# A change to a kernel

A Trainium2 kernel in raw Bass. Each change is traced through the code before it is run; then its result is given, and at the end why.

## The inputs

The reference program's inputs, by name, type and shape:

~~~text
x: float32 [2, 1024, 256]
ctx_1024: float32 [2, 77, 256]
mask_BxS2_bk0: bool [2, 77]
g_xattn: float32 [1]
g_ffn: float32 [1]
L0_xattn_W: float32 [256, 256]
L0_xattn_b: float32 [256]
L0_ffn_w_router: float32 [256, 8]
L0_ffn_fc1_w: float32 [8, 256, 512]
L0_ffn_fc2_w: float32 [8, 256, 256]
L0_ffn_gate_w: float32 [256, 512]
L0_ffn_up_w: float32 [256, 512]
L0_ffn_down_w: float32 [512, 256]
~~~

## The kernel

This version passes the check below. Parts that the changes do not touch are left out, as marked.

~~~python
import concourse.bass as bass
from concourse import mybir
from contextlib import ExitStack
F32 = mybir.dt.float32
F32R = mybir.dt.float32r
BF16 = mybir.dt.bfloat16
I32 = mybir.dt.int32
U8 = mybir.dt.uint8
ALU = mybir.AluOpType
ACT = mybir.ActivationFunctionType
X = mybir.AxisListType.X
P = 128
B, S, D = 2, 1024, 256
J = 77
E, I = 8, 256
F = 512
TOK = B * S
NT = TOK // P
TB = S // P
NG = 8
GT = NT // NG
GN = GT * P
K = D // P
FC = F // P
NS = 4
SN = TOK // NS
ST = SN // P
UNITS = NS * FC
REGION = TOK + P
PAD_ROW = E * REGION
ROW = D + 4
N_TILES = (2 * TOK + E * (P - 1)) // P
NOWHERE = 1.0e6
BIG = 1.0e30
EPS = 1e-5
SCH = 6
WCH = 3 * E
CHUNKS = SCH + WCH
SLOTS = 4
LOADS = 8
SMALL = 2 + K + K * E
NH = 2
HT = NT // NH
IN_A = 7
HELD = 3
U0 = UNITS - HELD
MID = tuple(IN_A + 2 * i for i in range(5))
LAST = tuple(range(CHUNKS - 3, CHUNKS))
LATER = {3: 1, 4: 1, 5: 1, 6: 1, 7: 1, 8: 2, 9: 2, 10: 3, 11: 3}
ORDER = list(range(SCH + 8)) + list(range(SCH + 12, CHUNKS)) + list(range(SCH + 8, SCH + 12))
def build(nc, x, ctx_t, ctx_in, mask, small, W_t, chunks, out):
    rows = nc.dram_tensor("rows", [PAD_ROW + P, ROW], F32).ap()
    parts = nc.dram_tensor("parts", [2 * TOK, D], F32).ap()
# ... lines 54 to 56 left out
    with ExitStack() as ctx:
        here = [16640]
        def at_byte(name, shape, dt, byte):
            return nc.alloc_sbuf_tensor_at(name, shape, dt, offset=byte)
        def sb(name, shape, dt=F32):
            n = 1
            for d in shape[1:]:
                n *= d
            n *= 2 if dt is BF16 else 1 if dt is U8 else 4
            h = at_byte(name, shape, dt, here[0])
            here[0] += (n + 31) // 32 * 32
            return h
        def sem(name):
            return ctx.enter_context(nc.semaphore(name))
# ... lines 71 to 77 left out
        acc = sb("acc", [P, NT, D])
# ... lines 79 to 92 left out
        xn = [at_byte(f"xn{i}", [P, GT, D], F32, a1 + 2048 * i) for i in range(2)]
        xt_hi = [at_byte(f"xt_hi{i}", [P, K, GN], F32R, a1 + 4096 + 2048 * i) for i in range(2)]
        xt_lo = [at_byte(f"xt_lo{i}", [P, K, GN], F32R, act_lo_at + 2048 * i) for i in range(2)]
        xp = [at_byte(f"xp{i}", [P, K, GN], F32, a1 + 8192 + 2048 * i) for i in range(2)]
        wt = at_byte("wt", [P, K, D], F32, a1 + 12288)
        wt_hi = at_byte("wt_hi", [P, K, D], F32R, act_hi_at)
        wt_lo = at_byte("wt_lo", [P, K, D], F32R, act_hi_at + 2048)
        y_raw = at_byte("y_raw", [J, B, D], F32, a1 + 14336)
        y_lo = at_byte("y_lo", [J, B, D], F32R, a1 + 14336)
        y_hi = at_byte("y_hi", [J, B, D], F32R, ew_hi_at + 6 * 2048)
        yT = at_byte("yT", [P, K, B * J], F32, a1 + 16384)
        yp = at_byte("yp", [P, K, B * J], F32, a1 + 17664)
# ... lines 105 to 126 left out
        before = sb("before", [P, P], BF16)
        sm = sb("sm", [P, SMALL])
        bcol = sm[:, 2:2 + K]
        wr_raw = sm[:, 2 + K:].rearrange("p (k e) -> p k e", e=E)
        wr = sb("wr", [P, K, 2 * E], F32R)
        tg = sb("tg", [P, 2])
        tgh = sb("tgh", [P, 2])
        half = sb("half", [P, GT * 2])
        st1 = sb("st1", [P, NT, 6])
        mv1 = sb("mv1", [P, NT, 2])
        nm1 = sb("nm1", [P, NT])
        ve1 = sb("ve1", [P, NT])
        rs1 = sb("rs1", [P, NT])
        st2 = sb("st2", [P, NT, 6])
        mv2 = sb("mv2", [P, NT, 2])
        nm2 = sb("nm2", [P, NT])
        ve2 = sb("ve2", [P, NT])
        rs2 = sb("rs2", [P, NT])
        nb2 = sb("nb2", [P, NT])
        s_max = sb("s_max", [P, NT])
        s_sum = sb("s_sum", [P, NT])
        s_inv = sb("s_inv", [P, NT])
        s_coef = sb("s_coef", [P, NT])
        pick = sb("pick", [P, NT, E], BF16)
        mx = sb("mx", [P, 2, NT])
        idx = sb("idx", [P, 2, NT])
        wsm = sb("wsm", [P, 4, NT])
        slotf = sb("slotf", [P, 2, HT])
        slot = sb("slot", [P, NH, 2, HT], I32)
# ... lines 156 to 175 left out
        assert here[0] <= 229376, here[0]
        bank = [ctx.enter_context(nc.psum_tensor(f"bank{i}", [P, 512], F32)) for i in range(8)]
        GU = ((bank[0], bank[1]), (bank[2], bank[3]))
        BD = ((bank[4], bank[7]), (bank[5], bank[6]), (bank[4], bank[7]), (bank[5], bank[6]))
        BP = (bank[1], bank[7])
        M_H, M_Y, M_A, M_X = (bank[0], bank[1]), (bank[4], bank[7]), bank[3], bank[2]
        names = """const_i const_c const_r const_m stats1 mean1 var_first pre1 rstd1 xn_ready yp_ps yp_r tanh_g tg_half mask_b wr_h wr_l
            xt_ps xt_h xt_l wt_h wt_l y_h y_l xp_ps xp sc_ps sc_in sc_max sc_exp eT_ps eT_h eT_l mt_ps s_inv coef resid stats2 mean2 pre2 pow2 rstd2 h_ready
            hT_ps ht_h ht_l lg_ps lg_read rt picked rank_ps placed wts low_expert w_sign w_tanh fields slots t_expm scattered pads tb tiles_known
            chunk_h chunk_lp chunk_lv gate_ps up_ps sil prod act_h act_l dn_ps dn_added
            xT_ps xT_h xT_l h1_ps m_sil m_prod aT_ps aT_h aT_l y2_ps y_sb dst_t dst_f w_f
            low_added done last_ps outs""".split()
        s = {n: sem(n) for n in names}
        x_in = [sem(f"x_in{g}") for g in range(NG)]
# ... lines 190 to 195 left out
        def after(eng, name, value):
            if not (isinstance(value, int) and value <= 0):
                eng.wait_ge(s[name], value)
        def bc_mid(ap, n):
            return ap.unsqueeze(1).broadcast_to([ap.shape[0], n, ap.shape[1]])
        def bc_last(ap, n):
            return ap.unsqueeze(2).broadcast_to([ap.shape[0], ap.shape[1], n])
        def at(t3, i):
            return t3[:, bass.ds(i, 1), :].rearrange("p a d -> p (a d)")
        def batch_of(g):
            return g // (NG // B)
        def chunk_bufs(i):
            c = ORDER[i]
            raw_, hi_, lo_ = (sw_raw, sw_hi, sw_lo) if c < SCH else (ew_raw, ew_hi, ew_lo)
            c = c if c < SCH else c - SCH
            return raw_[:, c, :], hi_[:, c, :], lo_[:, c, :]
        def by_pool(i):
            return i < IN_A or i in MID + LAST
        def chunks_at(slot_):
            return 1 if 1 <= slot_ <= IN_A else 0
        def cut_lo(eng, i):
            after(eng, "chunk_h", i + 1)
            raw_, hi_, lo_ = chunk_bufs(i)
            eng.tensor_tensor(out=lo_, in0=raw_, in1=hi_.bitcast(F32), op=ALU.subtract)\
                .then_inc(s["chunk_lp" if by_pool(i) else "chunk_lv"], 1)
        block = ctx.enter_context(nc.Block())
        @block.sync
        def _(sp):
            def load_x(g):
                b, t = g // (NG // B), GT * (g % (NG // B))
                sp.dma_start(acc[:, GT * g:GT * g + GT, :], x_v[b, :, t:t + GT, :]).then_inc(x_in[g], 16)
# ... lines 227 to 261 left out
            for g in range(NS - 1):
                after(sp, "done", g + 1)
                b, t = g // (NS // B), ST * (g % (NS // B))
                sp.dma_start(out_v[b, :, t:t + ST, :], acc[:, ST * g:ST * g + ST, :]).then_inc(s["outs"], 16)
            after(sp, "dn_added", TOK // P)
            sp.dma_start(out_v[B - 1, :, TB - 2:TB, :], acc[:, NT - 2:NT, :]).then_inc(s["outs"], 16)
            for p in range(SLOTS):
                sp.wait_ge(part_out[p], 16 * ((N_TILES + SLOTS - 1 - p) // SLOTS))
            after(sp, "outs", 16 * (NS + 1))
        @block.gpsimd
        def _(pool):
            pool.memset(ident[:], 0.0).then_inc(s["const_i"], 1)
            pool.memset(half[:], -0.5).then_inc(s["const_m"], 1)
            pool.wait_ge(s["const_i"], 1)
            pool.affine_select(out=ident[:], in_=ident[:], compare_op=ALU.not_equal, fill=1.0, base=0,
                               pattern=[[-1, P]], channel_multiplier=1).then_inc(s["const_i"], 1)
            pool.wait_ge(s["const_m"], 1)
            pre = {"1": 0, "2": 0}
            def rstd(which, sl, ve, mv, nm, rs):
                n = sl.stop - sl.start
                pool.tensor_scalar(ve[:, sl], mv[:, sl, 1], EPS, None, ALU.add).then_inc(s["pre" + which], 1)
                pool.tensor_scalar(nm[:, sl], mv[:, sl, 0], -1.0, None, ALU.mult).then_inc(s["pre" + which], 1)
                pre[which] += 2
                pool.wait_ge(s["pre" + which], pre[which])
                return pool.tensor_tensor(out=rs[:, sl], in0=ve[:, sl], in1=half[:, 0:n], op=ALU.pow)
            def rstd_first(g0, g1):
                pool.wait_ge(s["mean1"], g1)
                rstd("1", slice(GT * g0, GT * g1), ve1, mv1, nm1, rs1).then_inc(s["rstd1"], g1 - g0)
            def norm_first(g):
                after(pool, "rstd1", g + 1)
                after(pool, "xt_ps", g - 1)
                for j in range(GT):
                    i = GT * g + j
                    pool.tensor_scalar(xn[g % 2][:, j, :], acc[:, i, :], nm1[:, i:i + 1], rs1[:, i:i + 1],
                                       ALU.add, ALU.mult).then_inc(s["xn_ready"], 1)
            def rstd_second(g):
                pool.wait_ge(s["mean2"], g + 1)
                sl = slice(GT * g, GT * g + GT)
                rstd("2", sl, ve2, mv2, nm2, rs2).then_inc(s["pow2"], 1)
                pool.wait_ge(s["pow2"], g + 1)
                pool.tensor_tensor(out=nb2[:, sl], in0=nm2[:, sl], in1=rs2[:, sl], op=ALU.mult).then_inc(s["rstd2"], 1)
            after(pool, "var_first", 1)
            pool.tensor_tensor(out=rs1[:, 0:GT], in0=ve1[:, 0:GT], in1=half[:, 0:GT], op=ALU.pow).then_inc(s["rstd1"], 1)
            rstd_first(1, 2)
            pool.memset(ones[:], 1.0).then_inc(s["const_c"], 1)
            norm_first(1)
            pool.wait_ge(s["const_c"], 1)
            pool.affine_select(out=before[:], in_=ones[:], compare_op=ALU.is_gt, fill=0.0, base=0,
                               pattern=[[1, P]], channel_multiplier=-1).then_inc(s["const_c"], 1)
            for t_, step_, n_, base_, by_row in ((e_m8, 1, E, -E, 0), (e_reg, REGION, E, 0, 0),
                                                 (tix, 1, N_TILES, 0, 0), (e9, 1, E + 1, 0, 0),
                                                 (down3, -1, SLOTS, SLOTS - 1, 0)):
                pool.iota(t_[:], pattern=[[step_, n_]], base=base_, channel_multiplier=by_row,
                          allow_small_or_imprecise_dtypes=True).then_inc(s["const_c"], 1)
            pool.iota(hrows[:, :, D].rearrange("p (b t) -> p b t", b=B), pattern=[[S, B], [1, TB]], base=0,
                      channel_multiplier=TB, allow_small_or_imprecise_dtypes=True).then_inc(s["const_r"], 1)
            pool.memset(pad_rows[:, 0:D], 0.0).then_inc(s["const_r"], 1)
            pool.memset(pad_rows[:, D:D + 1], NOWHERE).then_inc(s["const_r"], 1)
            pool.memset(pad_rows[:, D + 1:ROW], 0.0).then_inc(s["const_r"], 3)
            def weight_fields(h):
                sl = slice(HT * h, HT * h + HT)
                after(pool, "tg_half", 2)
                after(pool, "w_tanh", h + 1)
                pool.tensor_scalar(hrows[:, sl, D + 2], wsm[:, 3, sl], tgh[:, 0:1], tgh[:, 0:1], ALU.mult, ALU.add)\
                    .then_inc(s["fields"], 1)
                pool.tensor_scalar(hrows[:, sl, D + 3], wsm[:, 3, sl], tgh[:, 1:2], None, ALU.mult)\
                    .then_inc(s["fields"], 1)
# ... lines 329 to 385 left out
        def _(a):
            a.dma_start(wt[:], W_t).then_inc(wt_in, 16)
            a.dma_start(yT[:], ctx_t).then_inc(yT_in, 16)
            a.dma_start(y_raw[:], ctx_in).then_inc(y_in, 16)
            def hi(out_, in_, name):
                return a.activation(out_, in_, ACT.Identity).then_inc(s[name], 1)
            def cut_hi(i):
                a.wait_ge(chunk_in[i // 2], 16)
                if i == IN_A:
                    after(a, "mt_ps", NG)
                if i == CHUNKS - 4:
                    after(a, "tiles_known", 3)
                hi(chunk_bufs(i)[1], chunk_bufs(i)[0], "chunk_h")
            a.wait_ge(small_in, 16)
            a.activation(tg[:], sm[:, 0:2], ACT.Tanh).then_inc(s["tanh_g"], 1)
            hi(wr[:, :, 0:E], wr_raw, "wr_h")
            a.wait_ge(wt_in, 16)
            hi(wt_hi[:], wt[:], "wt_h")
            def cut_context():
                a.wait_ge(y_in, 16)
                hi(y_hi[:], y_raw[:], "y_h")
            def context_relu():
                after(a, "yp_ps", 1)
                for o in range(K):
                    a.activation(yp[:, o, :], bank[7][:, o * B * J:(o + 1) * B * J], ACT.Relu, bias=bcol[:, o:o + 1])\
                        .then_inc(s["yp_r"], 1)
            def copy_xt(g):
                after(a, "xt_ps", g + 1)
                after(a, "xp_ps", K * (g - 1))
                hi(xt_hi[g % 2][:].rearrange("p k n -> p (k n)"), bank[0][:], "xt_h")
            def project_relu(g):
                after(a, "sc_ps", g - 1)
                for o in range(K):
                    after(a, "xp_ps", K * g + o + 1)
                    a.activation(xp[g % 2][:, o, :], BP[o][:, 0:GN], ACT.Relu, bias=bcol[:, o:o + 1])\
                        .then_inc(s["xp"], 1)
            def softmax_exp(g):
                after(a, "sc_max", g + 1)
                for j in range(GT):
                    i = GT * g + j
                    a.activation(s_in[g % 2][:, j, :], s_in[g % 2][:, j, :], ACT.Exp, bias=s_max[:, i:i + 1],
                                 accum_out=s_sum[:, i:i + 1]).then_inc(s["sc_exp"], 1)
            def copy_eT(g):
                after(a, "eT_ps", g + 1)
                after(a, "mt_ps", g - 1)
                hi(eT_hi[g % 2][:], bank[3][0:J, 0:GN], "eT_h")
            def norm_second(g):
                after(a, "rstd2", g + 1)
                for j in range(GT):
                    i = GT * g + j
                    a.activation(hrows[:, i, 0:D], acc[:, i, :], ACT.Identity, bias=nb2[:, i:i + 1],
                                 scale=rs2[:, i:i + 1]).then_inc(s["h_ready"], 1)
            def turn_h(g):
                after(a, "hT_ps", g + 1)
                hi(ht_hi[:, :, g * GN:(g + 1) * GN], bank[5][:].rearrange("p (k n) -> p k n", k=K), "ht_h")
            def silu(n):
                after(a, "gate_ps", n + 1)
                after(a, "act_l", n - 1)
                a.activation(act[:, n % 2, :], GU[n % 2][0][:], ACT.Silu).then_inc(s["sil"], 1)
            def silu_hi(n):
                after(a, "prod", n + 1)
                after(a, "dn_ps", n - 1)
                hi(act_hi[:, n % 2, :], act[:, n % 2, :], "act_h")
            def weight_tanh(h):
                sl = slice(HT * h, HT * h + HT)
                after(a, "wts", 3 * (h + 1))
                a.activation(wsm[:, 3, sl], wsm[:, 2, sl], ACT.Tanh).then_inc(s["w_tanh"], 1)
            done = 0
            copy_xt(0)
            context_relu()
            cut_context()
            for t in range(NG):
                if t > 3:
                    norm_second(t - 3)
                if 0 <= t - 1:
                    softmax_exp(t - 1)
                project_relu(t)
                if t <= 3:
                    copy_xt(t + 1)
                if 0 <= t - 1:
                    copy_eT(t - 1)
                if t == 3:
                    norm_second(0)
                if 4 <= t < NG - 1:
                    copy_xt(t + 1)
                if 0 <= t - 3:
                    turn_h(t - 3)
                for i in range(done, done + chunks_at(t)):
                    cut_hi(i)
                done += chunks_at(t)
            norm_second(NG - 3)
            turn_h(NG - 3)
# ... lines 478 to 500 left out
            def m_x(t, p):
                after(a, "xT_ps", t + 1)
                after(a, "h1_ps", t - 1)
                hi(m_xt_hi[:, p, :], M_X[:, 0:D], "xT_h")
            def m_silu(t, p):
                after(a, "h1_ps", t + 1)
                after(a, "aT_ps", t - 1)
                a.activation(act[:, p, 0:I], M_H[p][:, 0:I], ACT.Silu).then_inc(s["m_sil"], 1)
            def m_a(t, p):
                after(a, "aT_ps", t + 1)
                after(a, "y2_ps", t - 1)
                hi(act_hi[:, p, 0:I], M_A[:, 0:I], "aT_h")
            def m_y(t, p):
                after(a, "y2_ps", t + 1)
                after(a, "w_f", t + 1)
                if t >= SLOTS:
                    a.wait_ge(part_out[t % SLOTS], 16 * (t // SLOTS))
                a.activation(y_out[:, t % SLOTS, :], M_Y[p][:, 0:D], ACT.Identity, scale=w_t[:, t:t + 1])\
                    .then_inc(s["y_sb"], 1)
# ... lines 520 to 548 left out
        def _(v):
            TT, TS, STT = v.tensor_tensor, v.tensor_scalar, v.scalar_tensor_tensor
            def lo(out_, in_, hi_, name):
                return TT(out_, in_, hi_.bitcast(F32), ALU.subtract).then_inc(s[name], 1)
            def stats_first(g):
                v.wait_ge(x_in[g], 16)
                for j in range(GT):
                    v.bn_stats(st1[:, GT * g + j, :], acc[:, GT * g + j, :]).then_inc(s["stats1"], 1)
                v.wait_ge(s["stats1"], GT * g + GT)
                for j in range(GT):
                    ins = v.bn_aggr(mv1[:, GT * g + j, :], st1[:, GT * g + j, :])
                ins.then_inc(s["mean1"], 1)
            def softmax_in(g):
                after(v, "sc_ps", g + 1)
                after(v, "eT_ps", g - 1)
                TT(s_in[g % 2][:], bank[2][:, 0:GT * J].rearrange("p (t j) -> p t j", t=GT),
                   bc_mid(mbias[:, batch_of(g), :], GT), ALU.add).then_inc(s["sc_in"], 1)
                after(v, "sc_in", g + 1)
                v.tensor_reduce(s_max[:, GT * g:GT * g + GT], s_in[g % 2][:], X, ALU.max, negate=True)\
                    .then_inc(s["sc_max"], 1)
            def softmax_out(g):
                sl = slice(GT * g, GT * g + GT)
                after(v, "sc_exp", GT * (g + 1))
                v.reciprocal(s_inv[:, sl], s_sum[:, sl]).then_inc(s["s_inv"], 1)
                after(v, "s_inv", g + 1)
                TS(s_coef[:, sl], s_inv[:, sl], tg[:, 0:1], None, ALU.mult).then_inc(s["coef"], 1)
            def residual(g):
                after(v, "mt_ps", g + 1)
                after(v, "coef", g + 1)
                for j in range(GT):
                    i = GT * g + j
                    STT(out=acc[:, i, :], in0=bank[4][:, j * D:j * D + D], scalar=s_coef[:, i:i + 1], in1=acc[:, i, :],
                        op0=ALU.mult, op1=ALU.add).then_inc(s["resid"], 1)
            def stats_second(g):
                for j in range(GT):
                    after(v, "resid", GT * g + j + 1)
                    v.bn_stats(st2[:, GT * g + j, :], acc[:, GT * g + j, :]).then_inc(s["stats2"], 1)
                after(v, "stats2", GT * g + GT)
                for j in range(GT):
                    ins = v.bn_aggr(mv2[:, GT * g + j, :], st2[:, GT * g + j, :])
                ins.then_inc(s["mean2"], 1)
            def turn_x(g):
                after(v, "xt_h", g + 1)
                lo(xt_lo[g % 2][:].rearrange("p k n -> p (k n)"), bank[0][:],
                   xt_hi[g % 2][:].rearrange("p k n -> p (k n)"), "xt_l")
            def turn_e(g):
                after(v, "eT_h", g + 1)
                lo(eT_lo[g % 2][:], bank[3][0:J, 0:GN], eT_hi[g % 2][:], "eT_l")
            def turn_h(g):
                after(v, "ht_h", g + 1)
                sl = slice(g * GN, (g + 1) * GN)
                lo(ht_lo[:, :, sl], bank[5][:].rearrange("p (k n) -> p k n", k=K), ht_hi[:, :, sl], "ht_l")
            def product(n):
                after(v, "sil", n + 1)
                after(v, "up_ps", n + 1)
                TT(act[:, n % 2, :], act[:, n % 2, :], GU[n % 2][1][:], ALU.mult).then_inc(s["prod"], 1)
            def product_lo(n):
                after(v, "act_h", n + 1)
                after(v, "dn_ps", n - 1)
                lo(act_lo[:, n % 2, :], act[:, n % 2, :], act_hi[:, n % 2, :], "act_l")
            def add_down(g):
                after(v, "dn_ps", FC * g + FC if g < NS - 1 else 0)
                for j in range(ST):
                    i = ST * g + j
                    if g == NS - 1:
                        after(v, "last_ps", j // 2 + 1)
                    STT(out=acc[:, i, :], in0=BD[g][j // 2][:, (j % 2) * D:(j % 2) * D + D], scalar=tg[:, 1:2],
                        in1=acc[:, i, :], op0=ALU.mult, op1=ALU.add).then_inc(s["dn_added"], 1)
            stats_first(0)
            v.wait_ge(s["mean1"], 1)
            TS(ve1[:, 0:GT], mv1[:, 0:GT, 1], EPS, None, ALU.add).then_inc(s["var_first"], 1)
            after(v, "wt_h", 1)
            lo(wt_lo[:], wt[:], wt_hi[:], "wt_l")
            v.wait_ge(s["rstd1"], 1)
            for j in range(GT):
                TS(xn[0][:, j, :], acc[:, j, :], mv1[:, j, 0:1], rs1[:, j:j + 1], ALU.subtract, ALU.mult)\
                    .then_inc(s["xn_ready"], 1)
            stats_first(1)
            turn_x(0)
            stats_first(2)
            stats_first(3)
            v.wait_ge(mask_in, 16)
            TS(mbias[:], mrow[:], -BIG, None, ALU.mult).then_inc(s["mask_b"], 1)
            after(v, "wr_h", 1)
            lo(wr[:, :, E:2 * E], wr_raw, wr[:, :, 0:E], "wr_l")
            after(v, "tanh_g", 1)
            TS(tgh[:, 0:1], tg[:, 1:2], 0.5, None, ALU.mult).then_inc(s["tg_half"], 1)
            TS(tgh[:, 1:2], tg[:, 1:2], -1.0 / TOK, None, ALU.mult).then_inc(s["tg_half"], 1)
            n = {"rt": 0, "tb": 0}
            def then(ins, name="rt"):
                ins.then_inc(s[name], 1)
                n[name] += 1
                v.wait_ge(s[name], n[name])
            def read_logits(h):
                after(v, "lg_ps", (NG // NH) * (h + 1))
                lp = bank[6][:, HT * h * 2 * E:HT * (h + 1) * 2 * E].rearrange("p (t e) -> p t e", e=2 * E)
                v.tensor_copy(lgx[:], lp).then_inc(s["lg_read"], 1)
            def top(h, k):
                sl = slice(HT * h, HT * h + HT)
                then(v.tensor_reduce(mx[:, k, sl], lg[:], X, ALU.max))
                then(TT(qa[:], lg[:], bc_last(mx[:, k, sl], E), ALU.is_equal))
                then(TT(qa[:], qa[:], bc_mid(e_m8[:], HT), ALU.mult))
                then(v.tensor_reduce(idx[:, k, sl], qa[:], X, ALU.min))
                then(TT(oh[:, k], bc_mid(e_m8[:], HT), bc_last(idx[:, k, sl], E), ALU.is_equal))
            def first_choice(h):
                after(v, "lg_read", h + 1)
                then(TT(lg[:], lgx[:, :, 0:E], lgx[:, :, E:2 * E], ALU.add))
                top(h, 0)
            def second_choice(h):
                sl = slice(HT * h, HT * h + HT)
                then(STT(out=lg[:], in0=oh[:, 0], scalar=-BIG, in1=lg[:], op0=ALU.mult, op1=ALU.add))
                top(h, 1)
                TT(pick[:, sl, :], oh[:, 0], oh[:, 1], ALU.add).then_inc(s["picked"], 1)
            def weigh(h):
                sl = slice(HT * h, HT * h + HT)
                after(v, "picked", h + 1)
                TT(wsm[:, 0, sl], idx[:, 0, sl], idx[:, 1, sl], ALU.is_lt).then_inc(s["wts"], 1)
                TT(wsm[:, 1, sl], mx[:, 0, sl], mx[:, 1, sl], ALU.subtract).then_inc(s["wts"], 1)
                TT(hrows[:, sl, D + 1], idx[:, 0, sl], idx[:, 1, sl], ALU.min).then_inc(s["low_expert"], 1)
                after(v, "wts", 3 * h + 2)
                STT(out=wsm[:, 2, sl], in0=wsm[:, 0, sl], scalar=-0.5, in1=wsm[:, 1, sl], op0=ALU.add, op1=ALU.mult)\
                    .then_inc(s["wts"], 1)
            def slots(h, ps):
                after(v, "rank_ps", h + 1)
                rk = ps[:, 0:HT * E].rearrange("p (t e) -> p t e", e=E)
                TT(place[:], rk, bc_mid(e_reg[:], HT), ALU.add).then_inc(s["placed"], 1)
                after(v, "placed", h + 1)
                then(TT(q[:].rearrange("p k t e -> p k (t e)"), oh[:].rearrange("p k t e -> p k (t e)"),
                        bc_mid(place[:].rearrange("p t e -> p (t e)"), 2), ALU.mult))
                then(v.tensor_reduce(slotf[:], q[:], X, ALU.add))
                v.tensor_copy(slot[:, h], slotf[:]).then_inc(s["slots"], 1)
            def cut_later(u):
                mine = [i for i in range(IN_A, CHUNKS) if i not in MID + LAST]
                first = sum(m for w, m in LATER.items() if w < u)
                for i in mine[first:first + LATER.get(u, 0)]:
                    cut_lo(v, i)
                    after(v, "chunk_lv", mine.index(i) + 1)
            after(v, "y_h", 1)
            lo(y_lo[:], y_raw[:], y_hi[:], "y_l")
            after(v, "mask_b", 1)
            turn_x(1)
            for t in range(1, NG):
                softmax_in(t - 1)
                if 2 <= t:
                    residual(t - 2)
                if 0 <= t - 2:
                    stats_second(t - 2)
                if t == 1:
                    stats_first(4)
                if t == NG - 1:
                    after(v, "const_c", 7)
                    read_logits(0)
                softmax_out(t - 1)
                if t == 1:
                    stats_first(5)
                if t == 4:
                    stats_first(7)
                if t <= 2:
                    turn_x(t + 1)
                if t == NG - 1:
                    first_choice(0)
                turn_e(t - 1)
                if t == 3:
                    stats_first(6)
                if 3 <= t < NG - 1:
                    turn_x(t + 1)
                if 0 <= t - 3:
                    turn_h(t - 3)
            softmax_in(NG - 1)
            second_choice(0)
            weigh(0)
            turn_e(NG - 1)
            turn_h(NG - 3)
# ... lines 722 to 793 left out
            def m_x(t, p):
                after(v, "xT_h", t + 1)
                lo(m_xt_lo[:, p, :], M_X[:, 0:D], m_xt_hi[:, p, :], "xT_l")
            def m_dst(t):
                i = t % LOADS
                v.wait_ge(tile_in[i], 16 * (t // LOADS + 1))
                after(v, "t_expm", 1)
                TS(dst_tmp[:, t:t + 1], hrows[:, i, D + 1:D + 2], t_expm[:, t:t + 1], float(TOK),
                   ALU.not_equal, ALU.mult).then_inc(s["dst_t"], 1)
                after(v, "dst_t", t + 1)
                TT(dst[:, t:t + 1], dst_tmp[:, t:t + 1], hrows[:, i, D:D + 1], ALU.add).then_inc(s["dst_f"], 1)
                STT(out=w_t[:, t:t + 1], in0=dst_tmp[:, t:t + 1], scalar=hrows[:, i, D + 3:D + 4],
                    in1=hrows[:, i, D + 2:D + 3], op0=ALU.mult, op1=ALU.add).then_inc(s["w_f"], 1)
            def m_prod(t, p):
                after(v, "m_sil", t + 1)
                TT(act[:, p, 0:I], act[:, p, 0:I], M_H[p][:, I:2 * I], ALU.mult).then_inc(s["m_prod"], 1)
            def m_a(t, p):
                after(v, "aT_h", t + 1)
                lo(act_lo[:, p, 0:I], M_A[:, 0:I], act_hi[:, p, 0:I], "aT_l")
# ... lines 813 to 832 left out
            def add_low(g):
                sl = slice(ST * g, ST * g + ST)
                v.wait_ge(low_in[g], 16)
                after(v, "dn_added", ST * min(g + 1, NS - 1))
                TT(acc[:, sl, :], acc[:, sl, :], low_buf[:, sl, :], ALU.add).then_inc(s["low_added"], 1)
            def add_high(g):
                sl = slice(ST * g, ST * g + ST)
                v.wait_ge(high_in[g], 16)
                after(v, "low_added", g + 1)
                TT(acc[:, sl, :], acc[:, sl, :], high_buf[:, sl, :], ALU.add).then_inc(s["done"], 1)
# ... lines 843 to 859 left out
        def _(pe):
            both = lambda h, l, *ix: (h[ix], l[ix])
            full_ = slice(None)
            def mm3(ps, lhs, rhs, n, first=True, last=True, lone=True):
                i, total, ins = 0, 3 * n, None
                for k in range(n):
                    (lh, ll), (rh, rl) = lhs(k), rhs(k)
                    for a, b in ((lh, rh), (lh, rl), (ll, rh)):
                        ins = pe.matmul(ps, a, b, start=first and i == 0, stop=last and i == total - 1,
                                        skip_group_check=not lone)
                        i += 1
                return ins
            def project_context():
                pe.wait_ge(wt_in, 16)
                pe.wait_ge(yT_in, 16)
                for o in range(K):
                    for k in range(K):
                        ins = pe.matmul(bank[7][:, o * B * J:(o + 1) * B * J], wt[:, k, o * P:o * P + P], yT[:, k, :],
                                        start=k == 0, stop=k == K - 1)
                ins.then_inc(s["yp_ps"], 1)
            def turn_x(g):
                after(pe, "xn_ready", GT * (g + 1))
                after(pe, "xt_l", g)
                for k in range(K):
                    for j in range(GT):
                        ins = pe.transpose(bank[0][:, k * GN + j * P:k * GN + j * P + P],
                                           xn[g % 2][:, j, k * P:(k + 1) * P], ident[:])
                ins.then_inc(s["xt_ps"], 1)
            def project(g):
                after(pe, "wt_l", 1)
                after(pe, "xt_l", g + 1)
                after(pe, "xp", K * g)
                for o in range(K):
                    mm3(BP[o][:, 0:GN], lambda k: both(wt_hi, wt_lo, full_, k, slice(o * P, o * P + P)),
                        lambda k: both(xt_hi[g % 2], xt_lo[g % 2], full_, k, full_), K).then_inc(s["xp_ps"], 1)
            def scores(g):
                after(pe, "xp", K * (g + 1))
                after(pe, "sc_in", g)
                b = batch_of(g)
                for j in range(GT):
                    for k in range(K):
                        ins = pe.matmul(bank[2][:, j * J:(j + 1) * J], xp[g % 2][:, k, j * P:j * P + P],
                                        yp[:, k, b * J:(b + 1) * J], start=k == 0, stop=k == K - 1)
                ins.then_inc(s["sc_ps"], 1)
            def turn_e(g):
                after(pe, "sc_exp", GT * (g + 1))
                after(pe, "eT_l", g)
                for j in range(GT):
                    ins = pe.transpose(bank[3][0:J, j * P:(j + 1) * P], s_in[g % 2][:, j, :], ident[:])
                ins.then_inc(s["eT_ps"], 1)
            def matched(g):
                after(pe, "y_l", 1)
                after(pe, "eT_l", g + 1)
                after(pe, "resid", GT * g)
                b = batch_of(g)
                for j in range(GT):
                    ins = mm3(bank[4][:, j * D:j * D + D],
                              lambda k: both(eT_hi[g % 2], eT_lo[g % 2], full_, slice(j * P, j * P + P)),
                              lambda k: both(y_hi, y_lo, full_, b, full_), 1)
                ins.then_inc(s["mt_ps"], 1)
            def turn_h(g):
                after(pe, "h_ready", GT * (g + 1))
                after(pe, "ht_l", g)
                for k in range(K):
                    for j in range(GT):
                        ins = pe.transpose(bank[5][:, k * GN + j * P:k * GN + j * P + P],
                                           hrows[:, GT * g + j, k * P:(k + 1) * P], ident[:])
                ins.then_inc(s["hT_ps"], 1)
            def router(g):
                after(pe, "ht_l", g + 1)
                for j in range(GT):
                    i = GT * g + j
                    at_ = i * 2 * E
                    for k in range(K):
                        pe.matmul(bank[6][:, at_:at_ + 2 * E], ht_hi[:, k, i * P:(i + 1) * P], wr[:, k, :],
                                  start=k == 0, stop=False, skip_group_check=True)
                        ins = pe.matmul(bank[6][:, at_:at_ + E], ht_lo[:, k, i * P:(i + 1) * P], wr[:, k, 0:E],
                                        start=False, stop=k == K - 1, skip_group_check=True)
                ins.then_inc(s["lg_ps"], 1)
            def rank_in_tile(h, ps):
                here_ = HT * h
                pe.matmul(ps[:, 0:HT * E], before[:], pick[:, here_:here_ + HT, :].rearrange("p t e -> p (t e)"),
                          start=True, stop=False, skip_group_check=True)
            def rank_past(h, ps, j):
                t0, t1 = max(0, j + 1 - HT * h), HT + 1 if h == NH - 1 else HT
                return pe.matmul(ps[:, t0 * E:t1 * E].rearrange("p (t e) -> p t e", e=E), ones[:],
                                 bc_mid(pick[:, j, :], t1 - t0), start=False, stop=t1 == t0 + 1, skip_group_check=True)
            def rank_first(ps):
                after(pe, "picked", 1)
                rank_in_tile(0, ps)
                for j in range(HT - 1):
                    ins = rank_past(0, ps, j)
                ins.then_inc(s["rank_ps"], 1)
            def shared_in(ps, n, c, name):
                g, f = n // FC, n % FC
                mm3(ps[:], lambda k: both(sw_hi, sw_lo, full_, c + k, slice(f * P, f * P + P)),
                    lambda k: both(ht_hi, ht_lo, full_, k, slice(g * SN, (g + 1) * SN)), K).then_inc(s[name], 1)
            def gate(n):
                after(pe, "ht_l", (SN // GN) * (n // FC + 1))
                after(pe, "chunk_lp", 4)
                after(pe, "prod", n - 1)
                shared_in(GU[n % 2][0], n, 0, "gate_ps")
            def up(n):
                shared_in(GU[n % 2][1], n, 2, "up_ps")
            def gate_up(n):
                gate(n)
                up(n)
# ... lines 967 to 1003 left out
            def down_may_write(g, f):
                if f == 0 and g == 1:
                    after(pe, "tb", 1)
                elif f == 0:
                    after(pe, "dn_added", ST * (g - 1))
# ... lines 1009 to 1019 left out
                        ins.then_inc(s["last_ps"], 1)
                if n < UNITS - 1:
                    ins.then_inc(s["dn_ps"], 1)
            after(pe, "const_i", 2)
            for _ in range(14):
                pe.matmul(bank[2][:, 0:P], ident[:], ident[:], start=True, stop=True)
            turn_x(0)
            project_context()
            for t in range(NG):
                if t == 4:
                    after(pe, "wr_l", 1)
                if 0 <= t - 1:
                    scores(t - 1)
                if t == 0:
                    after(pe, "yp_r", K)
                if 2 <= t:
                    matched(t - 2)
                if t == 4:
                    turn_h(0)
                if t == NG - 1:
                    router(t - 4)
                project(t)
                if t + 1 < NG:
                    turn_x(t + 1)
                if 4 <= t:
                    turn_h(t - 3)
                if 0 <= t - 1:
                    turn_e(t - 1)
                if 0 <= t - 4 and t < NG - 1:
                    router(t - 4)
            gate(0)
            scores(NG - 1)
            matched(NG - 2)
            turn_h(NG - 3)
            up(0)
# ... lines 1055 to 1074 left out
            def m_turn_x(t, p):
                i = t % LOADS
                pe.wait_ge(tile_in[i], 16 * (t // LOADS + 1))
                after(pe, "xT_l", t)
                for k in range(K):
                    ins = pe.transpose(M_X[:, k * P:(k + 1) * P], hrows[:, i, k * P:(k + 1) * P], ident[:])
                ins.then_inc(s["xT_ps"], 1)
            def expert_of(t):
                return nc.values_load(t_w[0:1, bass.ds(t, 1)], engines=(mybir.EngineType.PE,), min_val=0,
                                      max_val=E - 1, skip_runtime_bounds_check_because="t_w is held to 0..E-1")
            def weights(e, c, lo_, hi_):
                return tuple(at(w, 3 * e + c)[:, lo_:hi_] for w in (ew_hi, ew_lo))
            def m_up(t, p, e):
                after(pe, "xT_l", t + 1)
                after(pe, "m_prod", t - 1)
                mm3(M_H[p][:], lambda k: both(m_xt_hi, m_xt_lo, full_, p, slice(k * P, k * P + P)),
                    lambda k: weights(e, k, 0, 512), K).then_inc(s["h1_ps"], 1)
            def m_turn_a(t, p):
                after(pe, "m_prod", t + 1)
                after(pe, "aT_l", t)
                for k in range(K):
                    ins = pe.transpose(M_A[:, k * P:(k + 1) * P], act[:, p, k * P:(k + 1) * P], ident[:])
                ins.then_inc(s["aT_ps"], 1)
            def m_down(t, p, e):
                after(pe, "aT_l", t + 1)
                after(pe, "y_sb", t - 1)
                mm3(M_Y[p][:, 0:D], lambda k: both(act_hi, act_lo, full_, p, slice(k * P, k * P + P)),
                    lambda k: weights(e, 2, k * D, k * D + D), K).then_inc(s["y2_ps"], 1)
# ... lines 1103 to 1146 left out
def kernel(**inputs):
# ... lines 1148 to 1172 left out
    args = [nc.dram_tensor(name, a.shape, _mybir.dt.from_np(a.dtype), kind="ExternalInput").ap()
            for name, a in arrays.items()]
    args.append(nc.dram_tensor("out_0", (2, 1024, 256), _mybir.dt.float32, kind="ExternalOutput").ap())
# ... lines 1176 to 1179 left out
~~~

## The check

Each version is built for the chip and then run in the instruction-level simulator with its race detector on. The run must end, and the outputs must be finite and agree with the reference within bounds. A version can fail by a data race, a semaphore race, a deadlock, NaN or inf, wrong values, a read of memory that it has not written, or a refusal by the build. The simulator fills memory that was never written with NaN and refuses most reads of bytes that still belong to an earlier tile. The race detector takes semaphore waits and drains, with what follows from them, as order. Queue order serves between TensorE's matmuls and transposes, except in the row-tile case below; on another engine it does not order a compute instruction's write after an earlier compute instruction's read, whatever the distance. It also counts as data races, when nothing orders them, two engines on one PSUM bank and 32-partition quadrant, reads included; two matmuls from different row tiles of one tiling mode into one bank and quadrant; and two Pool instructions in which different Q7 cores both read or both write the same 16 partitions, the cores being counted from each operand's start partition. A wait on an engine's compute instruction covers its earlier compute instructions. Most reads of SBUF or PSUM bytes last written under another tensor's name are refused, padding included.

## Change 1, to the kernel above

~~~diff
--- before.py
+++ after.py
@@ -134,7 +134,6 @@
         half = sb("half", [P, GT * 2])
         st1 = sb("st1", [P, NT, 6])
         mv1 = sb("mv1", [P, NT, 2])
-        nm1 = sb("nm1", [P, NT])
         ve1 = sb("ve1", [P, NT])
         rs1 = sb("rs1", [P, NT])
         st2 = sb("st2", [P, NT, 6])
@@ -146,7 +145,6 @@
         s_max = sb("s_max", [P, NT])
         s_sum = sb("s_sum", [P, NT])
         s_inv = sb("s_inv", [P, NT])
-        s_coef = sb("s_coef", [P, NT])
         pick = sb("pick", [P, NT, E], BF16)
         mx = sb("mx", [P, 2, NT])
         idx = sb("idx", [P, 2, NT])
@@ -179,8 +177,8 @@
         BD = ((bank[4], bank[7]), (bank[5], bank[6]), (bank[4], bank[7]), (bank[5], bank[6]))
         BP = (bank[1], bank[7])
         M_H, M_Y, M_A, M_X = (bank[0], bank[1]), (bank[4], bank[7]), bank[3], bank[2]
-        names = """const_i const_c const_r const_m stats1 mean1 var_first pre1 rstd1 xn_ready yp_ps yp_r tanh_g tg_half mask_b wr_h wr_l
-            xt_ps xt_h xt_l wt_h wt_l y_h y_l xp_ps xp sc_ps sc_in sc_max sc_exp eT_ps eT_h eT_l mt_ps s_inv coef resid stats2 mean2 pre2 pow2 rstd2 h_ready
+        names = """const_i const_c const_r const_m neg2 stats1 mean1 var_first pre1 rstd1 xn_ready yp_ps yp_r tanh_g tg_half mask_b wr_h wr_l
+            xt_ps xt_h xt_l wt_h wt_l y_h y_l xp_ps xp sc_ps sc_in sc_max sc_exp eT_ps eT_h eT_l mt_ps s_inv resid stats2 mean2 pre2 pow2 rstd2 h_ready
             hT_ps ht_h ht_l lg_ps lg_read rt picked rank_ps placed wts low_expert w_sign w_tanh fields slots t_expm scattered pads tb tiles_known
             chunk_h chunk_lp chunk_lv gate_ps up_ps sil prod act_h act_l dn_ps dn_added
             xT_ps xT_h xT_l h1_ps m_sil m_prod aT_ps aT_h aT_l y2_ps y_sb dst_t dst_f w_f
@@ -280,25 +278,27 @@
             def rstd(which, sl, ve, mv, nm, rs):
                 n = sl.stop - sl.start
                 pool.tensor_scalar(ve[:, sl], mv[:, sl, 1], EPS, None, ALU.add).then_inc(s["pre" + which], 1)
-                pool.tensor_scalar(nm[:, sl], mv[:, sl, 0], -1.0, None, ALU.mult).then_inc(s["pre" + which], 1)
-                pre[which] += 2
+                pre[which] += 1
+                if nm is not None:
+                    pool.tensor_scalar(nm[:, sl], mv[:, sl, 0], -1.0, None, ALU.mult).then_inc(s["neg2"], 1)
                 pool.wait_ge(s["pre" + which], pre[which])
                 return pool.tensor_tensor(out=rs[:, sl], in0=ve[:, sl], in1=half[:, 0:n], op=ALU.pow)
             def rstd_first(g0, g1):
                 pool.wait_ge(s["mean1"], g1)
-                rstd("1", slice(GT * g0, GT * g1), ve1, mv1, nm1, rs1).then_inc(s["rstd1"], g1 - g0)
+                rstd("1", slice(GT * g0, GT * g1), ve1, mv1, None, rs1).then_inc(s["rstd1"], g1 - g0)
             def norm_first(g):
                 after(pool, "rstd1", g + 1)
                 after(pool, "xt_ps", g - 1)
                 for j in range(GT):
                     i = GT * g + j
-                    pool.tensor_scalar(xn[g % 2][:, j, :], acc[:, i, :], nm1[:, i:i + 1], rs1[:, i:i + 1],
-                                       ALU.add, ALU.mult).then_inc(s["xn_ready"], 1)
+                    pool.tensor_scalar(xn[g % 2][:, j, :], acc[:, i, :], mv1[:, i, 0:1], rs1[:, i:i + 1],
+                                       ALU.subtract, ALU.mult).then_inc(s["xn_ready"], 1)
             def rstd_second(g):
                 pool.wait_ge(s["mean2"], g + 1)
                 sl = slice(GT * g, GT * g + GT)
                 rstd("2", sl, ve2, mv2, nm2, rs2).then_inc(s["pow2"], 1)
                 pool.wait_ge(s["pow2"], g + 1)
+                pool.wait_ge(s["neg2"], g + 1)
                 pool.tensor_tensor(out=nb2[:, sl], in0=nm2[:, sl], in1=rs2[:, sl], op=ALU.mult).then_inc(s["rstd2"], 1)
             after(pool, "var_first", 1)
             pool.tensor_tensor(out=rs1[:, 0:GT], in0=ve1[:, 0:GT], in1=half[:, 0:GT], op=ALU.pow).then_inc(s["rstd1"], 1)
@@ -403,11 +403,12 @@
             hi(wt_hi[:], wt[:], "wt_h")
             def cut_context():
                 a.wait_ge(y_in, 16)
-                hi(y_hi[:], y_raw[:], "y_h")
+                after(a, "tanh_g", 1)
+                a.activation(y_hi[:], y_raw[:], ACT.Identity, scale=tg[0:J, 0:1]).then_inc(s["y_h"], 1)
             def context_relu():
                 after(a, "yp_ps", 1)
                 for o in range(K):
-                    a.activation(yp[:, o, :], bank[7][:, o * B * J:(o + 1) * B * J], ACT.Relu, bias=bcol[:, o:o + 1])\
+                    a.activation(yp[:, o, :], bank[5][:, o * B * J:(o + 1) * B * J], ACT.Relu, bias=bcol[:, o:o + 1])\
                         .then_inc(s["yp_r"], 1)
             def copy_xt(g):
                 after(a, "xt_ps", g + 1)
@@ -457,6 +458,8 @@
             for t in range(NG):
                 if t > 3:
                     norm_second(t - 3)
+                if t == 4:
+                    turn_h(0)
                 if 0 <= t - 1:
                     softmax_exp(t - 1)
                 project_relu(t)
@@ -468,7 +471,7 @@
                     norm_second(0)
                 if 4 <= t < NG - 1:
                     copy_xt(t + 1)
-                if 0 <= t - 3:
+                if 0 <= t - 4:
                     turn_h(t - 3)
                 for i in range(done, done + chunks_at(t)):
                     cut_hi(i)
@@ -570,14 +573,12 @@
                 sl = slice(GT * g, GT * g + GT)
                 after(v, "sc_exp", GT * (g + 1))
                 v.reciprocal(s_inv[:, sl], s_sum[:, sl]).then_inc(s["s_inv"], 1)
-                after(v, "s_inv", g + 1)
-                TS(s_coef[:, sl], s_inv[:, sl], tg[:, 0:1], None, ALU.mult).then_inc(s["coef"], 1)
             def residual(g):
                 after(v, "mt_ps", g + 1)
-                after(v, "coef", g + 1)
+                after(v, "s_inv", g + 1)
                 for j in range(GT):
                     i = GT * g + j
-                    STT(out=acc[:, i, :], in0=bank[4][:, j * D:j * D + D], scalar=s_coef[:, i:i + 1], in1=acc[:, i, :],
+                    STT(out=acc[:, i, :], in0=bank[4][:, j * D:j * D + D], scalar=s_inv[:, i:i + 1], in1=acc[:, i, :],
                         op0=ALU.mult, op1=ALU.add).then_inc(s["resid"], 1)
             def stats_second(g):
                 for j in range(GT):
@@ -617,16 +618,15 @@
             stats_first(0)
             v.wait_ge(s["mean1"], 1)
             TS(ve1[:, 0:GT], mv1[:, 0:GT, 1], EPS, None, ALU.add).then_inc(s["var_first"], 1)
-            after(v, "wt_h", 1)
-            lo(wt_lo[:], wt[:], wt_hi[:], "wt_l")
+            stats_first(1)
             v.wait_ge(s["rstd1"], 1)
             for j in range(GT):
                 TS(xn[0][:, j, :], acc[:, j, :], mv1[:, j, 0:1], rs1[:, j:j + 1], ALU.subtract, ALU.mult)\
                     .then_inc(s["xn_ready"], 1)
-            stats_first(1)
+            after(v, "wt_h", 1)
+            lo(wt_lo[:], wt[:], wt_hi[:], "wt_l")
             turn_x(0)
             stats_first(2)
-            stats_first(3)
             v.wait_ge(mask_in, 16)
             TS(mbias[:], mrow[:], -BIG, None, ALU.mult).then_inc(s["mask_b"], 1)
             after(v, "wr_h", 1)
@@ -634,6 +634,7 @@
             after(v, "tanh_g", 1)
             TS(tgh[:, 0:1], tg[:, 1:2], 0.5, None, ALU.mult).then_inc(s["tg_half"], 1)
             TS(tgh[:, 1:2], tg[:, 1:2], -1.0 / TOK, None, ALU.mult).then_inc(s["tg_half"], 1)
+            stats_first(3)
             n = {"rt": 0, "tb": 0}
             def then(ins, name="rt"):
                 ins.then_inc(s[name], 1)
@@ -683,36 +684,39 @@
                 for i in mine[first:first + LATER.get(u, 0)]:
                     cut_lo(v, i)
                     after(v, "chunk_lv", mine.index(i) + 1)
-            after(v, "y_h", 1)
-            lo(y_lo[:], y_raw[:], y_hi[:], "y_l")
+            turn_x(1)
             after(v, "mask_b", 1)
-            turn_x(1)
             for t in range(1, NG):
                 softmax_in(t - 1)
                 if 2 <= t:
                     residual(t - 2)
                 if 0 <= t - 2:
                     stats_second(t - 2)
+                if t == 4:
+                    turn_h(0)
                 if t == 1:
+                    after(v, "y_h", 1)
+                    STT(out=y_lo[:], in0=y_raw[:], scalar=tg[0:J, 0:1], in1=y_hi[:].bitcast(F32), op0=ALU.mult,
+                        op1=ALU.subtract).then_inc(s["y_l"], 1)
                     stats_first(4)
                 if t == NG - 1:
                     after(v, "const_c", 7)
                     read_logits(0)
                 softmax_out(t - 1)
-                if t == 1:
+                if t == 2:
                     stats_first(5)
-                if t == 4:
-                    stats_first(7)
                 if t <= 2:
                     turn_x(t + 1)
                 if t == NG - 1:
                     first_choice(0)
                 turn_e(t - 1)
+                if 3 <= t < NG - 1:
+                    turn_x(t + 1)
                 if t == 3:
                     stats_first(6)
-                if 3 <= t < NG - 1:
-                    turn_x(t + 1)
-                if 0 <= t - 3:
+                if t == 4:
+                    stats_first(7)
+                if 0 <= t - 4:
                     turn_h(t - 3)
             softmax_in(NG - 1)
             second_choice(0)
@@ -874,7 +878,7 @@
                 pe.wait_ge(yT_in, 16)
                 for o in range(K):
                     for k in range(K):
-                        ins = pe.matmul(bank[7][:, o * B * J:(o + 1) * B * J], wt[:, k, o * P:o * P + P], yT[:, k, :],
+                        ins = pe.matmul(bank[5][:, o * B * J:(o + 1) * B * J], wt[:, k, o * P:o * P + P], yT[:, k, :],
                                         start=k == 0, stop=k == K - 1)
                 ins.then_inc(s["yp_ps"], 1)
             def turn_x(g):
@@ -887,13 +891,20 @@
                 ins.then_inc(s["xt_ps"], 1)
             def project(g):
                 after(pe, "wt_l", 1)
-                after(pe, "xt_l", g + 1)
+                after(pe, "xt_h", g + 1)
                 after(pe, "xp", K * g)
-                for o in range(K):
-                    mm3(BP[o][:, 0:GN], lambda k: both(wt_hi, wt_lo, full_, k, slice(o * P, o * P + P)),
-                        lambda k: both(xt_hi[g % 2], xt_lo[g % 2], full_, k, full_), K).then_inc(s["xp_ps"], 1)
+                for i, (w_, x_) in enumerate(((wt_hi, xt_hi), (wt_lo, xt_hi), (wt_hi, xt_lo))):
+                    if i == 2:
+                        after(pe, "xt_l", g + 1)
+                    for o in range(K):
+                        for k in range(K):
+                            ins = pe.matmul(BP[o][:, 0:GN], w_[:, k, o * P:o * P + P], x_[g % 2][:, k, :],
+                                            start=i == 0 and k == 0, stop=i == 2 and k == K - 1, skip_group_check=True)
+                        if i == 2:
+                            ins.then_inc(s["xp_ps"], 1)
             def scores(g):
                 after(pe, "xp", K * (g + 1))
+                after(pe, "yp_r", K)
                 after(pe, "sc_in", g)
                 b = batch_of(g)
                 for j in range(GT):
@@ -919,6 +930,7 @@
                 ins.then_inc(s["mt_ps"], 1)
             def turn_h(g):
                 after(pe, "h_ready", GT * (g + 1))
+                after(pe, "yp_r", K)
                 after(pe, "ht_l", g)
                 for k in range(K):
                     for j in range(GT):
@@ -1023,15 +1035,11 @@
             after(pe, "const_i", 2)
             for _ in range(14):
                 pe.matmul(bank[2][:, 0:P], ident[:], ident[:], start=True, stop=True)
+            project_context()
             turn_x(0)
-            project_context()
             for t in range(NG):
-                if t == 4:
-                    after(pe, "wr_l", 1)
                 if 0 <= t - 1:
                     scores(t - 1)
-                if t == 0:
-                    after(pe, "yp_r", K)
                 if 2 <= t:
                     matched(t - 2)
                 if t == 4:
@@ -1041,10 +1049,14 @@
                 project(t)
                 if t + 1 < NG:
                     turn_x(t + 1)
+                if 0 <= t - 1 < 4:
+                    turn_e(t - 1)
                 if 4 <= t:
                     turn_h(t - 3)
-                if 0 <= t - 1:
+                if 4 <= t - 1:
                     turn_e(t - 1)
+                if t == 4:
+                    after(pe, "wr_l", 1)
                 if 0 <= t - 4 and t < NG - 1:
                     router(t - 4)
             gate(0)
~~~

### Trace

1. Hunks in diff order.
- `nm1` and `s_coef` leave SBUF. Later `sb` addresses move down.
- `names`: `neg2` arrives, `coef` goes.
- `rstd`: `pre` counts one per call. The negated mean is made only for `nm2`, counted on `neg2`.
- `norm_first`: reads `mv1[:, i, 0:1]` with subtract.
- `cut_context`: `y_hi` is scaled by `tg[0:J, 0:1]`.
- `context_relu`, `project_context`: bank 7 becomes bank 5.
- ScalarE loop: `turn_h(0)` moves to the front of trip 4.
- `softmax_out`, `residual`: `s_inv` replaces `s_coef`.
- VectorE prologue: `stats_first(1)` now stands ahead of the `xn[0]` writes, `wt_lo` after them, `stats_first(3)` later.
- VectorE loop: `y_lo`, `stats_first(5..7)`, `turn_x`, `turn_h(0)` move.
- TensorE `project`: hi terms first, `xt_l` waited late. `scores` and `turn_h` gain `yp_r`.
- TensorE order: `project_context` before `turn_x(0)`; `turn_e` earlier for trips 1 to 4; `wr_l` later.

2. Space and names. SBUF use only shrinks, by two tensors of 16 floats per partition. No printed line still names `nm1`, `s_coef` or `coef`.

3. `rstd`. For which "1", `pre1` rises by 1 and the wait is for that count, so `ve` is written before the pow. For which "2", the call for g increments `pre2` and `neg2` once each; `rstd_second(g)` waits `neg2` at g+1 before reading `nm2`. Trips 0, 3 and 7 give 1, 4 and 8 if groups are called in order. That holds on the counts.

4. `norm_first(1)` reads `mv1` on Pool. Pool waited `mean1` at 2 in `rstd_first(1, 2)`, and that increment sits on the last `bn_aggr` of the group. The means are ordered. A `[P, 1]` fp32 scalar pair is already the form VectorE uses for `xn[0]`.

5. Context scaling. `tg` is written by ScalarE with `tanh_g`, and `after(a, "tanh_g", 1)` stands before the read. VectorE waits `tanh_g` in its prologue and `y_h` before the `y_lo` instruction. `y_lo` is `y_raw * tg - y_hi`, the remainder of the same product, so hi plus lo gives the gated context. `residual` then multiplies by `s_inv` alone: the same algebra. `residual(0)` at t=2 waits `s_inv` 1, made by `softmax_out(0)` at t=1.

6. Bank 5. `project_context` writes two column groups in turn, each finished before the next start flag, so clearing the bits harms nothing. ScalarE reads after `yp_ps`. The next TensorE writer there is `turn_h(0)`, which waits `yp_r` K. Bank 7 is then touched first by `project(0)`, with no earlier reader. The conflict question closes on `after(pe, "yp_r", K)`.

7. `project` order. Banks 1 and 7 each get start at i=0, k=0 and stop at i=2, k=1, with 6 matmuls per bank. Interleaving is over different banks, so no start clears another's bits; the PSUM page of the Trainium skill puts the zero region at one bank by quadrants. `xp_ps` gets K increments per g, in order o=0, 1, so `project_relu` waiting `K*g+o+1` reads finished sums. `copy_xt(g)` waits `xp_ps` at `K*(g-1)`, after all reads of the slot by group g-2. `xt_lo` follows through `xt_h`. Closed.

8. The moved `stats_first(1)`. Who raises `xn_ready`? VectorE does, twice, for `xn[0]`; Pool does, twice per group, in `norm_first(g)`. TensorE's `turn_x(0)` waits `after(pe, "xn_ready", GT * (g + 1))`, that is 2. Can Pool's two increments for group 1 arrive before VectorE's two?
 - Old order on VectorE: `xn[0]` writes, then `stats_first(1)`. Pool's `pool.wait_ge(s["mean1"], g1)` with g1=2 thus covered the `xn[0]` instructions, since a wait on an engine's compute instruction covers its earlier compute instructions.
 - New order on VectorE: `stats_first(0)`, `ve1`, `stats_first(1)`, wait `rstd1` 1, `xn[0]` j=0, j=1. `mean1` reaches 2 ahead of both writes.

9. Pool's path, by hand. It waits `var_first` 1, then does the pow of group 0 (`rstd1` 1), waits `mean1` 2, adds eps, waits `pre1` 1, does the pow (`rstd1` 2), runs the `ones` memset, then `norm_first(1)`. There it waits `rstd1` 2, its own count. `after(pool, "xt_ps", g - 1)` has value 0 and emits nothing. The two `tensor_scalar` instructions increment `xn_ready`. None of these waits is on anything VectorE does after `stats_first(1)`.

10. Is there another edge? VectorE's `xn[0]` waits `rstd1` at 1, which orders Pool before VectorE, not the reverse. No Pool wait in this stretch is on TensorE or ScalarE. So Pool's increments 1 and 2 and VectorE's are unordered, and the value 2 can be reached by two of Pool's, or one from each. TensorE would then transpose `xn[0]` while VectorE may not have written it. Timing may usually favour VectorE, as it has only two instructions left, but no wait makes it so. This is a wait that different increments can meet. The later waits of 4, 6 and so on need all earlier increments and do not share this fault at group 1.

11. Deadlock check of the remaining order. ScalarE trip 4 runs `norm_second(1)`, then `turn_h(0)` waiting `hT_ps` 1; TensorE trip 4 gives that after `scores(3)` and `matched(2)`, needing `eT_l` 3 and `resid` 4, both from VectorE trip 3. VectorE trip 4 waits `ht_h` 1 after `residual(2)`, whose `mt_ps` 3 precedes TensorE's `turn_h(0)`. `turn_h(1)` on TensorE waits `ht_l` 1, given there. No cycle.

12. The moved `y_lo` stands at VectorE t=1 after `softmax_in(0)`; `matched(0)` at TensorE t=2 waits `y_l` 1. `turn_x(1)` ahead of it needs ScalarE's `copy_xt(1)` in trip 0, after `project_relu(0)`, which needs `xt_l` 1 and `wt_l`, both issued earlier by VectorE. `wr_l` is waited before `router(0)`, its first reader. Pool's later `rstd_first` calls lie in left-out lines, so their fit with the later `stats_first(5)` cannot be read.

13. Weighing. Values, space, banks and the printed waits all come out in order except `xn_ready`. Moving `stats_first(1)` ahead of the `xn[0]` writes took away the only order between VectorE's and Pool's increments of it. The ambiguity exists on every schedule, whichever engine happens to be first, so the race detector is expected to report a semaphore race at `turn_x(0)`. The unordered transpose read of `xn[0]` is the same fault seen as a data race and ranks second.

Verdict before the run: it fails with a semaphore race (chance of passing: 7 in 100).

### Result

The version failed with a semaphore race.

~~~text
SemaphoreRace: Pool (I-1033) increments semaphore 110:xn_ready from 2 to 3 and is not ordered after PE (I-3377)'s wait for it >= 2, which can be met by DVE (I-2328) (incremented it to 1), DVE (I-2329) (incremented it to 2) and also by DVE (I-2328) (incremented it to 1) and this update: on hardware the wait may pass after either.
~~~

## Trying a fix

Steps 8 to 10 found it: PE (I-3377) is `turn_x(0)` waiting for 2, DVE (I-2328, I-2329) writes `xn[0]`, Pool (I-1033) is in `norm_first(1)`. The repair must put Pool's increments after DVE's two; a Pool wait keeps the moved `stats_first(1)`.

~~~diff
--- before.py
+++ after.py
@@ -305,4 +305,5 @@
             rstd_first(1, 2)
             pool.memset(ones[:], 1.0).then_inc(s["const_c"], 1)
+            pool.wait_ge(s["xn_ready"], GT)
             norm_first(1)
             pool.wait_ge(s["const_c"], 1)
~~~

Before `norm_first(1)` only VectorE raises `xn_ready`, so Pool's wait for `GT` can be met by its two increments alone, and Pool's own come after them. No cycle arises: VectorE's writes need `rstd1` 1, which Pool has already given. No count or address changes. The remaining risk is a second fault, likely in how Pool's left-out calls meet the later `stats_first(5)`; it weighs less than the closed race. Chance of passing: 85 in 100.

The patched version passed the check.

The pass confirms that the added wait closes the race, which cures the fault, though the patched version was not run on a chip. The wait also holds Pool's two `tensor_scalar` instructions on `xn[1]` behind the writes of `xn[0]`, so that overlap is given up. A separate count for VectorE's increments, waited for in `turn_x`, would spare it. So the try is too strict where it says that the repair must put Pool's increments after DVE's two: placing them after TensorE's wait, or using a separate count, would close the race as well. The moved `stats_first(1)` stays.

## Why change 1 failed

An increment that a wait did not count is safe when it is ordered after the wait or after the increments that the wait counted. Before the change, Pool's `mean1` wait gave that order. A chip would be exposed too: the Trainium skill's architecture page says engines synchronize only through semaphores, so `xn[0]` could be transposed before it is written.

The trace in hindsight. Step 8 decided it by comparing the old and new VectorE order around `mean1`; steps 9 and 10 found no substitute edge. Those steps hold. Step 1 errs in one item: `turn_e` stands earlier only in trip 4. In trips 1 to 3 no `turn_h` ran before it in the original, so its place is unchanged; this does not touch the verdict.

Step 13's second fault, the unordered read of `xn[0]`, has the same cause. The patched version lacks it, because TensorE's count of 2 can be met only by VectorE's writes.

Step 10's remark on later waits is right but thinly argued: by count alone, four Pool increments could meet `turn_x(1)`'s 4. One wait that closes it in the failing version is that of `project(0)`, ahead of it on TensorE, for `wt_l`, which VectorE raises after the `xn[0]` writes.

Step 3's "if groups are called in order" and step 12's Pool calls rest on left-out lines. The pass of the patched version shows only that the checker found no fault in either.

To carry over. When a change moves a producer's work past an instruction whose semaphore another engine waits on, check whether both engines increment a shared counter, and whether that wait was what kept the second engine's increments behind the first's. If it was, another order for them, behind the first's increments or behind the wait that counts those, or a count of their own, closes the race.
